# A change to a kernel

A Trainium2 kernel in raw Bass. Each change is traced through the code before it is run; then its result is given, and at the end why.

## The inputs

From the reference program:

~~~python
kernel_name = 'mk_gnn_resnorm_d4_gnn_r8_0f7d98'
~~~

The reference program's inputs, by name, type and shape:

~~~text
x: float32 [6250, 128]
src: int32 [100000]
dst: int32 [100000]
edge_type_8: int32 [100000]
edge_weight: float32 [100000]
node_type_8: int32 [6250]
L0_gnn_weights: float32 [4, 128, 128]
L1_gnn_w_comp_k: float32 [8, 4]
L1_gnn_w_basis_k: float32 [4, 16384]
L1_gnn_w_comp_q: float32 [8, 4]
L1_gnn_w_basis_q: float32 [4, 16384]
L1_gnn_w_comp_v: float32 [8, 4]
L1_gnn_w_basis_v: float32 [4, 16384]
L1_gnn_w_comp_a: float32 [8, 4]
L1_gnn_w_basis_a: float32 [4, 16384]
L1_gnn_relation_pri: float32 [8, 8]
L1_gnn_relation_att: float32 [8, 8, 16, 16]
L1_gnn_relation_msg: float32 [8, 8, 16, 16]
L1_gnn_loop_weight: float32 [128, 128]
L1_gnn_bias: float32 [128]
L2_gnn_W_l: float32 [128, 128]
L2_gnn_W_r: float32 [128, 128]
L2_gnn_att: float32 [4, 32]
L2_gnn_bias: float32 [128]
L3_gnn_Wq: float32 [128, 128]
L3_gnn_bq: float32 [128]
L3_gnn_Wk: float32 [128, 128]
L3_gnn_bk: float32 [128]
L3_gnn_Wv: float32 [128, 128]
L3_gnn_bv: float32 [128]
L3_gnn_Wo: float32 [128, 128]
L3_gnn_bo: float32 [128]
~~~

## The kernel

This version passes the check below. Parts that the changes do not touch are left out, as marked.

~~~python
from contextlib import ExitStack
import concourse.bass as bass
from concourse import mybir
ALU = mybir.AluOpType
ACT = mybir.ActivationFunctionType
AX = mybir.AxisListType
F32 = mybir.dt.float32
BF16 = mybir.dt.bfloat16
I32 = mybir.dt.int32
P = 128
N = 6250
E = 100000
D = 128
NBLK = -(-N // P)
# ... lines 15 to 18 left out
G = 4
# ... lines 20 to 23 left out
HIS = NBLK + 1
CH = -(-((E + NBLK * P - 1) // P) // (G * SLOTS)) * G * SLOTS
# ... lines 26 to 32 left out
WG = 8
WCH = WG * G
WINDOWS = GROUPS // WG
RING = 16
ROWS = 15
LAG = 14
NBD = NBLK + NBLK % 2
NPD = NBD * P
TQ = 104
QT = CH // TQ
SPARE = SLOTS * G
# ... lines 44 to 55 left out
def tools(nc, k, ctx, phase):
    def sb(name, shape, dt=F32):
        return ctx.enter_context(nc.sbuf_tensor(f"{phase}_{name}", shape, dt))
    def ps(name, shape, dt=F32):
        return ctx.enter_context(nc.psum_tensor(f"{phase}_{name}", shape, dt))
    def sem(name):
        semaphore = nc.alloc_semaphore(f"{phase}_{name}")
        k.semaphores.append(semaphore)
        return semaphore
# ... lines 65 to 90 left out
def load_blocks(nc, engine, chunk, count, most=NBLK - 1):
# ... lines 92 to 95 left out
def mark(nc, onehots, count, number):
    chunks, width = onehots.shape[1], onehots.shape[2]
    return nc.vector.tensor_tensor(
        onehots, count[:, 0:width].rearrange("p (a j) -> p a j", a=1).to_broadcast([P, chunks, width]),
        number.rearrange("p (g a) -> p g a", a=1).to_broadcast([P, chunks, width]), ALU.is_equal)
# ... lines 101 to 104 left out
def make_constants(nc, k):
    with ExitStack() as ctx:
        sb, ps, sem = tools(nc, k, ctx, "const")
# ... lines 108 to 122 left out
        @block.vector
        def _(dve):
# ... lines 125 to 130 stand in the diff
        raw = sb("raw", [P, len(fields) + 1, EC], I32)
        hi = sb("hi", [P, EC], I32)
# ... lines 133 to 135 left out
        step = sem("step")
# ... lines 137 to 163 left out
def prefill(nc, k, tables, name):
    with ExitStack() as ctx:
        sb, ps, sem = tools(nc, k, ctx, name)
        pad = sb("pad", [P, CH, 4])
        filled = sem("filled")
# ... lines 169 to 171 left out
        def _(dve):
            nc.vector.memset(pad[:, :, 0:1], -1.0)
            nc.vector.memset(pad[:, :, 1:4], 0.0).then_inc(filled, 1)
        @block.sync
        def _(sp):
            sp.wait_ge(filled, 1)
# ... lines 178 to 182 left out
def histogram(nc, k, keys, counts, name):
    with ExitStack() as ctx:
        sb, ps, sem = tools(nc, k, ctx, name)
        batch = 2 * G
        steps = EC // batch // 2
        oh_hi = sb("oh_hi", [P, 2, batch, HIS], BF16)
        oh_lo = sb("oh_lo", [P, 2, batch, P], BF16)
        zero = sb("zero", [P, P], BF16)
        total = ps("total", [HIS, P])
        onehots = sem("onehots")
# ... lines 193 to 196 left out
        def _(dve):
            nc.vector.memset(zero[:], 0.0).then_inc(zeroed, 1)
            with dve.Fori(0, steps) as i:
# ... lines 200 to 207 stand in the diff
        def _(pe):
            pe.sem_inc(summed, 2)
            pe.wait_ge(zeroed, 1)
            nc.tensor.matmul(total[:], zero[:, 0:HIS], zero[:], start=True, stop=False, skip_group_check=True)
            with pe.Fori(0, steps) as i:
                for b in range(2):
                    pe.wait_ge(onehots, i * 2 + b + 1)
# ... lines 215 to 218 left out
def place_blocks(nc, k, counts, first_place, o, name):
    with ExitStack() as ctx:
        sb, ps, sem = tools(nc, k, ctx, name)
        edges = sb("edges", [HIS, 1])
# ... lines 223 to 233 left out
        turned = ps("turned", [P, P])
# ... lines 235 to 286 left out
def scatter_edges(nc, k, rec, keys, first_place, table, name):
    with ExitStack() as ctx:
        sb, ps, sem = tools(nc, k, ctx, name)
        oh_hi = sb("oh_hi", [P, SLOTS, G, HIS], BF16)
        oh_lo = sb("oh_lo", [P, SLOTS, G, P], BF16)
        oh_hi_t = sb("oh_hi_t", [HIS, 2, G, P])
        next_sb = sb("next_sb", [HIS, 2, P])
# ... lines 294 to 296 left out
        earlier = sb("earlier", [P, 2, G])
# ... lines 298 to 304 stand in the diff
        onehots = sem("onehots")
# ... lines 306 to 318 left out
        def _(act):
            def turn_onehots(n, b):
                act.wait_ge(turned_ok, n + 1)
                act.wait_ge(looked, n * G + G)
                nc.scalar.copy(oh_hi_t[:, b, :, :], turned[:, b, 0:G, :]).then_inc(hi_t, 1)
            def a_round(i, first):
                for s in range(SLOTS):
# ... lines 326 to 328 left out
                    nc.scalar.copy(records[:, s, :, :], rec[:, bass.ds(i * SLOTS * G + s * G, G), :]).then_inc(taken, 1)
# ... lines 330 to 338 left out
        def _(pe):
# ... lines 340 to 346 left out
            pe.wait_ge(onehots, 1)
            turn_onehots(0)
            with pe.Fori(0, groups // SLOTS) as i:
                for s in range(SLOTS):
# ... lines 351 to 354 left out
                    for g in range(G):
# ... lines 356 to 360 left out
                        if g == 0:
                            pe.wait_ge(taken, n + 1)
                            pe.wait_ge(onehots, n + 2)
                            for h in range(G):
                                last = nc.tensor.transpose(keyrow[:, b, h, :],
                                                           records[:, s, h, 0:1].to_broadcast([P, P]), k.ident[:])
                            last.then_inc(rows, 1)
                            turn_onehots((s + 1) % SLOTS)
        @block.vector
# ... lines 370 to 377 stand in the diff
            def a_round(i, first):
# ... lines 379 to 413 left out
def read_order(nc, k, table, o, breaks, ints, floats, name):
    with ExitStack() as ctx:
        sb, ps, sem = tools(nc, k, ctx, name)
        lst = sb("lst", [TQ, QT, P * 4])
        prev = sb("prev", [TQ, QT, P * 4])
        starts = sb("starts", [TQ, QT, P])
# ... lines 420 to 426 stand in the diff
        turned_ok = sem("turned_ok")
# ... lines 428 to 430 left out
        def chunk_major(row):
            return table[row:row + NSLOT, :].rearrange("(q p e) f -> p q (e f)", q=QT, e=P)
        @block.sync
        def _(sp):
# ... lines 435 to 437 left out
            sp.dma_start(breaks[0:NSLOT].rearrange("(q p e) -> p q e", q=QT, e=P), breaks_sb[:]).then_inc(stored, 16)
# ... lines 439 to 441 left out
        def _(pe):
            pe.wait_ge(loaded, 32)
            for n, (f, _) in enumerate(fields):
# ... lines 445 to 451 stand in the diff
            pe.wait_ge(found, 1)
# ... lines 453 to 459 stand in the diff
        def _(dve):
# ... lines 461 to 465 left out
            dve.wait_ge(found, 1)
# ... lines 467 to 473 stand in the diff
                    nc.vector.tensor_tensor(dst, src, base, ALU.subtract).then_inc(done, 1)
                else:
                    nc.vector.tensor_copy(dst, src).then_inc(done, 1)
            dve.wait_ge(done, len(fields) + 1)
            nc.vector.memset(o.begins[0:1, 0:CH:WCH], 1.0)
# ... lines 479 to 481 left out
def hop(nc, k, o, table_in, table_out, name, tally=None, rank=None):
    with ExitStack() as ctx:
        sb, ps, sem = tools(nc, k, ctx, name)
        total = sb("total", [P, NBLK, D])
        odd = sb("odd", [P, NBLK, D])
        rows = sb("rows", [P, DEEP, G, D])
        weighted = sb("weighted", [P, SLOTS, G, P])
        sums = ps("sums", [P, 2, G, D])
        got = [sem(f"got{s}") for s in range(DEEP)]
        hot = sem("hot")
# ... lines 492 to 496 left out
        if tally is not None:
            tally_hi = sb("tally_hi", [P, 2, G, HIS], BF16)
            tally_lo = sb("tally_lo", [P, 2, G, P], BF16)
# ... lines 500 to 502 left out
            marked = sem("marked")
            tallied = sem("tallied")
        ranking = 0
        if rank is not None:
            keys, rec, first_place, places, at_column, groups = rank
            ranking = groups // (DEEP // 2)
            assert ranking * (DEEP // 2) == groups
            oh_hi = sb("oh_hi", [P, SLOTS, G, HIS], BF16)
            oh_lo = sb("oh_lo", [P, SLOTS, G, P], BF16)
            oh_hi_t = sb("oh_hi_t", [HIS, 2, G, P])
            next_sb = sb("next_sb", [HIS, 2, P])
            picked = sb("picked", [P, G, P])
            same = sb("same", [P, G, P])
            base = sb("base", [P, 2, G])
# ... lines 517 to 523 stand in the diff
            onehots = sem("onehots")
            turned_ok = sem("turned_ok")
# ... lines 526 to 541 left out
        if rank is not None:
            @block.scalar
            def _(act):
                def turn_onehots(r, b):
                    act.wait_ge(turned_ok, r + 1)
                    act.wait_ge(looked, r * G + G)
                    nc.scalar.copy(oh_hi_t[:, b, :, :], turned[:, b, 0:G, :]).then_inc(hi_t, 1)
# ... lines 549 to 577 left out
        def _(pe):
# ... lines 579 to 600 left out
            def a_round(i, first, ranks):
                for s in range(DEEP):
# ... lines 603 to 611 left out
                    if tally is not None:
                        pe.wait_ge(marked, n + 1)
# ... lines 614 to 624 left out
            if rank is not None:
# ... lines 626 to 628 left out
                pe.wait_ge(onehots, 1)
                for h in range(G):
                    last = nc.tensor.transpose(turned[:, 0, h, :], oh_hi[:, 0, h, :], k.identb[:])
                last.then_inc(turned_ok, 1)
            all_rounds(pe, a_round)
        @block.vector
        def _(dve):
# ... lines 636 to 642 stand in the diff
                blocks = load_blocks(nc, dve.engine, o.block[:, bass.ds(n * G, G)], G)
                dve.wait_ge(summed, n + SLOTS + 1)
                for g in range(G):
                    dve.wait_ge(added, n * G + g + 2 * G - 1)
                    here = (total, odd)[g % 2][:, bass.ds(blocks[g], 1), :]
# ... lines 648 to 655 stand in the diff
                dve.wait_ge(looked, r * G + G)
                rank_hot(r + 2, (s + 2) % SLOTS)
# ... lines 658 to 685 left out
            def a_round(i, first, ranks):
                for s in range(DEEP):
                    b = s % 2
                    n = i * DEEP + s
                    dve.wait_ge(summed, n + 1)
                    weigh(n, s % SLOTS)
# ... lines 692 to 699 stand in the diff
                        r = i * (DEEP // 2) + s // 2
# ... lines 701 to 729 left out
def softmax_pass(nc, k, o, index, table, row, head, values_at, spread, att, peaks, total, reload, name):
    heads = D // head
    strips = P // heads
    per = WCH // strips
    length = per * P
    at = D if values_at is not None else 0
    sums_of = heads * (2 if peaks else 1)
    width = at + sums_of
    ring = ROWS if values_at is not None else DEEP
    with ExitStack() as ctx:
        sb, ps, sem = tools(nc, k, ctx, name)
        rows = sb("rows", [P, ring, G, row])
        onehot = sb("onehot", [P, RING, G, P], BF16)
        onehot_t = sb("onehot_t", [P, 2, G, P])
        onehot_f = sb("onehot_f", [P, 2, G, P])
# ... lines 745 to 751 stand in the diff
        zero = sb("zero", [P, max(P, 2 * width)], BF16)
        of_head = sb("of_head", [P, heads])
        of_head_b = sb("of_head_b", [P, heads], BF16)
        of_strip = sb("of_strip", [P, strips])
# ... lines 756 to 763 left out
        carry = sb("carry", [heads, 1 + WINDOWS * strips])
        breaks_in = sb("breaks_in", [heads, 2 * strips])
        carry_back = sb("carry_back", [heads, strips + 1])
        first_place = sb("first_place", [heads, WINDOWS])
        first_hot = sb("first_hot", [heads, P])
# ... lines 769 to 779 stand in the diff
        hot = sem("hot")
        turned_ok = sem("turned_ok")
        copied = sem("copied")
        spread_ok = sem("spread_ok")
        bent = sem("bent")
        paired = sem("paired")
# ... lines 786 to 807 left out
        reloaded = sem("reloaded")
# ... lines 809 to 815 stand in the diff
        @block.sync
        def _(sp):
            for s in range(strips):
                sp.dma_start(brk[s * heads:(s + 1) * heads, :, :],
                             brk_h[s * length:s * length + NSLOT].rearrange("(a w l) -> a w l", a=1, l=WCH * P)
                             [:, :, 0:length + 1].to_broadcast([heads, WINDOWS, length + 1])).then_inc(loaded, 16)
# ... lines 822 to 827 left out
        def _(pool):
            for n in range(GROUPS):
                s = n % ring
                if n >= ring:
                    pool.wait_ge(weighed if at else scored, n - ring + 1)
# ... lines 833 to 839 left out
        def _(act):
            def window_of(t):
                return t // WG, t % WG * G
            for n in range(slots):
                m = n - LAG
                if n < GROUPS:
                    act.wait_ge(turned_ok, n + 1)
                    if n >= 2:
                        act.wait_ge(spread_ok, n - 1)
                    nc.scalar.copy(onehot_t[:, n % 2, :, :], turned[:, n % 2, 0:G, :]).then_inc(copied, 1)
                if att is not None and 0 <= n - 1 < GROUPS:
                    act.wait_ge(spread_ok, n)
# ... lines 852 to 858 stand in the diff
                    if m >= 2:
                        act.wait_ge(summed, m - 1)
                    if at:
                        act.wait_ge(raised, w + 1)
                        nc.scalar.copy(terms[:, m % 2, :, at:width], weights[:, w % 2, c:c + G, :])
                    nc.scalar.copy(onehot_f[:, m % 2, :, :], onehot[:, m % RING, :, :]).then_inc(widened, 1)
# ... lines 865 to 869 left out
                    nc.scalar.activation(factor[:], gap[:], ACT.Exp).then_inc(factored, 1)
# ... lines 871 to 877 stand in the diff
            pe.wait_ge(ready, 1)
            nc.tensor.transpose(small[0:heads, 0:P], of_head[:], k.ident[:])
            nc.tensor.matmul(small[0:heads, P:P + WINDOWS], k.ident[:, 0:1].to_broadcast([P, heads]),
                             o.place[:, 0:CH:WCH], start=True, stop=True).then_inc(made, 1)
            for n in range(slots):
                if n < GROUPS:
                    b = n % 2
                    pe.wait_ge(hot, n + 1)
                    if n >= 2:
                        pe.wait_ge(copied, n - 1)
                    for g in range(G):
                        last = nc.tensor.transpose(turned[:, b, g, :], onehot[:, n % RING, g, :], k.identb[:])
                    last.then_inc(turned_ok, 1)
                t = n - 1
                if 0 <= t < GROUPS:
                    b = t % 2
# ... lines 894 to 900 stand in the diff
                        last = nc.tensor.matmul(own[:, b, g, :], onehot_t[:, b, g, :], spread[:, bass.ds(blocks[g], 1), :],
                                                start=True, stop=(att is None))
                        if att is not None:
                            last = nc.tensor.matmul(own[:, b, g, :], k.ident[:], rows[:, t % ring, g, 0:D],
# ... lines 905 to 964 left out
        def _(dve):
            steps = [0]
            def step(ins):
                steps[0] += 1
                ins.then_inc(d, 1)
            def settled():
                dve.wait_ge(d, steps[0])
# ... lines 972 to 975 left out
                                    ALU.max).then_inc(ready, 1)
# ... lines 977 to 982 stand in the diff
                m = n - LAG
# ... lines 984 to 992 stand in the diff
                if n == 4:
                    dve.wait_ge(loaded, 16 * strips)
                    nc.vector.tensor_reduce(low[:, 0, :], brk[:, :, 0:length], AX.X, ALU.min)
                    step(nc.vector.tensor_reduce(low[:, 1, :], brk[:, :, 1:length + 1], AX.X, ALU.min))
                    settled()
# ... lines 998 to 1013 left out
                if 0 <= t < GROUPS:
                    b = t % 2
                    if att is None:
# ... lines 1017 to 1020 left out
                        nc.vector.tensor_tensor(pair[:, b, :, :], own[:, b, :, :], rows[:, t % ring, :, 0:D],
                                                ALU.mult).then_inc(paired, 1)
# ... lines 1023 to 1032 stand in the diff
                                                      ALU.add, ALU.max))
                if third is not None:
                    gaps = brk[:, third, :]
                    settled()
                    step(nc.vector.tensor_tensor_scan(forth2[:], gaps[:, 0:length], back[:], come[:, 0:1], ALU.add, ALU.max))
                if 0 <= t < GROUPS:
                    w, c = t // WG, t % WG * G
                    dve.wait_ge(paired, t + 1)
# ... lines 1041 to 1053 left out
                if second is not None:
                    here = slice(1 + second * strips, 1 + (second + 1) * strips)
# ... lines 1056 to 1068 left out
                if third is not None:
                    gaps = brk[:, third, :]
                    settled()
                    if third >= 1:
                        dve.wait_ge(turned_back, third)
                    nc.vector.tensor_tensor_scan(top[:, ::-1], gaps[:, 1:length + 1][:, ::-1], forth2[:, ::-1],
                                                 come[:, 1:2], ALU.add, ALU.max).then_inc(topped, 1)
# ... lines 1076 to 1082 stand in the diff
                        dve.wait_ge(summed, (w - 1) * WG)
                        if at:
# ... lines 1085 to 1092 left out
                if at and 0 <= m < GROUPS:
# ... lines 1094 to 1097 left out
                    nc.vector.tensor_tensor(
# ... lines 1099 to 1101 left out
                        .to_broadcast([P, G, heads, head]), ALU.mult).then_inc(weighed, 1)
# ... lines 1103 to 1121 left out
                if 0 <= m < GROUPS:
# ... lines 1123 to 1128 left out
                    here = total[:, bass.ds(at_block[0], G), :]
                    nc.vector.tensor_tensor(here, here, sums[:, :, 0:width], ALU.add).then_inc(added, 1)
                w = window(n, 15)
                if w is not None and w >= 1:
# ... lines 1133 to 1136 left out
                    here = total[:, bass.ds(at_block[0], 1), :].rearrange("p a f -> p (a f)")
                    if at:
                        mine = here[:, 0:D].rearrange("p (h f) -> p h f", h=heads)
# ... lines 1140 to 1144 left out
def weigh_and_sum(nc, k, o, index, table, spread, total, name):
    heads = 8
    row = 2 * D + heads
    with ExitStack() as ctx:
        sb, ps, sem = tools(nc, k, ctx, name)
        rows = sb("rows", [P, SLOTS, G, row])
        ring = sb("ring", [P, SLOTS, G], I32)
        onehot = sb("onehot", [P, 2, G, P], BF16)
        onehot_f = sb("onehot_f", [P, 2, G, P])
        onehot_t = sb("onehot_t", [P, 2, G, P], BF16)
        pair = sb("pair", [P, 2, G, D])
# ... lines 1156 to 1163 stand in the diff
        running = sem("running")
        hot_ok = sem("hot_ok")
        turned_ok = sem("turned_ok")
        copied = sem("copied")
# ... lines 1168 to 1173 stand in the diff
        added = sem("added")
        d = sem("d")
        block = ctx.enter_context(nc.Block())
        @block.scalar
        def _(act):
            def list_rows(n, s):
                act.wait_ge(weighed, n + 1)
                nc.scalar.copy(ring[:, s, :], index[:, bass.ds(n * G, G)]).then_inc(listed, 1)
            def take_onehots(n, b):
                act.wait_ge(turned_ok, n + 2)
                act.wait_ge(spread_ok, n + 1)
                nc.scalar.copy(onehot_t[:, b, :, :], turned[:, b, 0:G, :]).then_inc(copied, 1)
            def widen(n, b):
                act.wait_ge(summed, n + 1)
                nc.scalar.copy(onehot_f[:, b, :, :], onehot[:, b, :, :]).then_inc(widened, 1)
            act.sem_inc(copied, 2)
# ... lines 1190 to 1193 left out
            with act.Fori(0, ROUNDS) as i:
                for s in range(SLOTS):
# ... lines 1196 to 1199 left out
                    nc.scalar.activation(weight[:, b, :, :], score[:, b, :, :], ACT.Exp).then_inc(raised, 1)
# ... lines 1201 to 1213 left out
        def _(pe):
            def spread_own(n, b):
                blocks = load_blocks(nc, pe.engine, o.block[:, bass.ds(n * G, G)], G)
                pe.wait_ge(hot_ok, n + 1)
                pe.wait_ge(copied, n + 1)
# ... lines 1219 to 1221 left out
                pe.wait_ge(copied, n + 3)
# ... lines 1223 to 1244 left out
                    last.then_inc(summed, 1)
# ... lines 1246 to 1252 stand in the diff
                nc.vector.tensor_tensor(here, here, sums[:, b, g:g + 1, :], ALU.add).then_inc(added, 1)
# ... lines 1254 to 1259 stand in the diff
                    n = i * SLOTS + s
                    b = s % 2
                    adding = not (first and s < 2)
                    if adding:
                        blocks = load_blocks(nc, dve.engine, o.block[:, bass.ds(n * G - 2 * G, G)], G)
# ... lines 1265 to 1304 left out
HEADS1, HEADS2, HEADS3 = 8, 4, 8
PIECE = 10
PIECES = NBD // PIECE
assert PIECES * PIECE == NBD
BATCH = 5
BATCHES = NBD // BATCH
assert BATCHES * BATCH == NBD and BATCHES % 2 == 0
def in_steps(engine, step):
    count = [0]
# ... lines 1314 to 1318 left out
def at(n, value):
    return isinstance(n, int) and n == value
def turn_weights(nc, k, pairs, name):
    with ExitStack() as ctx:
        sb, ps, sem = tools(nc, k, ctx, name)
        w = sb("w", [P, len(pairs), D])
        turned = ps("turned", [P, 512])
# ... lines 1326 to 1343 left out
def load_all(nc, k, pairs, name):
    with ExitStack() as ctx:
        sb, ps, sem = tools(nc, k, ctx, name)
        loaded = sem("loaded")
        block = ctx.enter_context(nc.Block())
        @block.sync
        def _(sp):
            for out, source in pairs:
                sp.dma_start(out, source).then_inc(loaded, 16)
            sp.wait_ge(loaded, 16 * len(pairs))
def row_on_all(vector):
    return vector.rearrange("(a f) -> a f", a=1).to_broadcast([P, vector.shape[0]])
def split_parts(nc, k, source, spread, at, name, shared=None):
    width = source.shape[2]
    with ExitStack() as ctx:
        sb, ps, sem = tools(nc, k, ctx, name)
# ... lines 1360 to 1380 left out
def layernorm(nc, k, x, out, name, shared=None):
    with ExitStack() as ctx:
        sb, ps, sem = tools(nc, k, ctx, name)
# ... lines 1384 to 1387 left out
        scale = sb("scale", [P, NBD])
# ... lines 1389 to 1392 left out
        step = sem("step")
# ... lines 1394 to 1398 left out
        def _(dve):
            chain = in_steps(dve, step)
            dve.sem_inc(summed, 2)
            for n in range(PIECES):
                here = x[:, n * PIECE:(n + 1) * PIECE, :]
# ... lines 1404 to 1435 left out
def polynomial(nc, k, hops, weights, name, shared=None):
    with ExitStack() as ctx:
        sb, ps, sem = tools(nc, k, ctx, name)
# ... lines 1439 to 1441 left out
        turned = ps("turned", [P, 2, 4, P])
# ... lines 1443 to 1445 left out
        own = sem("own")
        turned_ok = sem("turned_ok")
        copied = sem("copied")
# ... lines 1449 to 1518 left out
        sb, ps, sem = tools(nc, k, ctx, name)
# ... lines 1520 to 1524 left out
        step = sem("step")
# ... lines 1526 to 1553 left out
def relation_weights(nc, k, att, msg, pri, att_sb, msg_sb, name, shared=None):
    head = D // HEADS1
    with ExitStack() as ctx:
        sb, ps, sem = tools(nc, k, ctx, name)
# ... lines 1558 to 1586 left out
def relation_tables(nc, k, bases, att_sb, msg_sb, mix, queries, table, name, shared=None):
    with ExitStack() as ctx:
        sb, ps, sem = tools(nc, k, ctx, name)
# ... lines 1590 to 1596 left out
        turned = ps("turned", [P, 4, P])
# ... lines 1598 to 1600 left out
        own = sem("own")
# ... lines 1602 to 1610 left out
        right = sem("right")
# ... lines 1612 to 1641 left out
            def step(n, b, saved):
                if not at(n, NBD - 1):
                    own_rows(n + 1, 1 - b)
                    take_turned(n + 1, 1 - b)
                if not at(n, 0):
                    take_rows(n - 1, 1 - b, saved)
                act.wait_ge(turned_kv, n + 1)
                nc.scalar.copy(kvt[:], turned[:, 2:4, :]).then_inc(kvt_ok, 1)
# ... lines 1650 to 1664 left out
            def step(n, b, saved):
                pe.wait_ge(xt_ok, n + 1)
                if not at(n, 0):
                    pe.wait_ge(mixed, n)
                for j in range(3):
                    nc.tensor.matmul(based[:, j, :, :], xt[:, b, :], w[:, j, :], start=True,
                                     stop=True).then_inc(based_ok, 1)
                if not at(n, 0):
                    pe.wait_ge(kvt_ok, n)
                if not at(n, NBD - 1):
                    turn_x(n + 1, 1 - b)
                if not at(n, 0):
                    if not at(n, 1):
                        pe.wait_ge(left, n - 1)
                        pe.wait_ge(right, n - 1)
                    relate()
                pe.wait_ge(mixed, n + 1)
                if not at(n, NBD - 1):
                    pe.wait_ge(xt_ok, n + 2)
                for j in range(2):
                    turn = nc.tensor.transpose(turned[:, 2 + j, :], kv[:, j, :], k.ident[:])
                turn.then_inc(turned_kv, 1)
# ... lines 1687 to 1701 left out
            def step(n, b, saved):
                for basis in range(BASES):
                    for j, out in enumerate((queries[:, bass.ds(n, 1), :], kv[:, 0:1, :], kv[:, 1:2, :])):
                        part = based[:, j:j + 1, basis, :]
                        by = mix[:, bass.ds(n, 1), j * BASES + basis:j * BASES + basis + 1].rearrange("p a b -> p (a b)")
                        if basis == 0:
                            dve.wait_ge(based_ok, n * 3 + 1 + j)
                            if j > 0 and not at(n, 0):
                                dve.wait_ge(turned_kv, n)
                            made = nc.vector.tensor_scalar(out, part, by, None, ALU.mult)
                        else:
                            dve.wait_ge(d, n * 12 + (basis - 1) * 3 + j + 1)
                            made = nc.vector.scalar_tensor_tensor(out=out, in0=part, scalar=by, in1=out,
                                                                  op0=ALU.mult, op1=ALU.add)
                        made.then_inc(d, 1)
                dve.wait_ge(d, n * 12 + 12)
                dve.sem_inc(mixed, 1)
                if not at(n, 0):
                    take_rows(n - 1, 1 - b, saved)
            in_blocks(dve, step)
            take_rows(NBD - 1, 1, 16 * (NBD // 2 - 1))
def relation_output(nc, k, total, base, loop_w, bias, mix, name):
    pairs = NBD // 2
    with ExitStack() as ctx:
        sb, ps, sem = tools(nc, k, ctx, name)
# ... lines 1727 to 1731 left out
        turned_sb = sb("turned_sb", [P, 2, 4, P])
# ... lines 1733 to 1739 stand in the diff
        own = sem("own")
        turned_ok = sem("turned_ok")
        copied = sem("copied")
        based_ok = sem("based_ok")
        weights = sem("weights")
# ... lines 1745 to 1748 left out
        def _(sp):
            sp.dma_start(w[:].rearrange("p (b o) -> p b o", b=BASES), base.rearrange("b (i o) -> i b o", o=D)).then_inc(loaded, 16)
            sp.dma_start(wl[:], loop_w).then_inc(loaded, 16)
            sp.dma_start(bias_row[:], row_on_all(bias)).then_inc(loaded, 16)
        @block.scalar
        def _(act):
            def own_rows(n, b):
# ... lines 1756 to 1758 left out
                nc.scalar.copy(inputs[:, b, 1, :, :], k.x[:, bass.ds(n * 2, 2), :]).then_inc(own, 1)
            def a_pair(n, b, last=False):
# ... lines 1761 to 1764 left out
                nc.scalar.copy(turned_sb[:, b, :, :], turned[:, b, :, :]).then_inc(copied, 1)
                act.wait_ge(done, n + 1)
                nc.scalar.copy(by[:, b, :, :], mix[:, bass.ds(n * 2, 2), 3 * BASES:4 * BASES]).then_inc(weights, 1)
# ... lines 1768 to 1800 left out
        def _(dve):
# ... lines 1802 to 1813 left out
            def a_pair(n, b):
# ... lines 1815 to 1829 left out
                here = k.x[:, bass.ds(n * 2, 2), :]
# ... lines 1831 to 1836 left out
def project(nc, k, source, w, bias, outputs, name):
    width = w.shape[1]
    with ExitStack() as ctx:
        sb, ps, sem = tools(nc, k, ctx, name)
# ... lines 1841 to 1843 left out
        turned = ps("turned", [P, 1024])
        product = ps("product", [P, 2, -(-BATCH * width // 512) * 512])
        own = sem("own")
        turned_ok = sem("turned_ok")
        copied = sem("copied")
# ... lines 1849 to 1930 left out
def self_scores(nc, k, left, right, att_row, scores, name):
    with ExitStack() as ctx:
        sb, ps, sem = tools(nc, k, ctx, name)
        pair = sb("pair", [P, PIECE, D])
        step = sem("step")
        block = ctx.enter_context(nc.Block())
        @block.vector
        def _(dve):
            chain = in_steps(dve, step)
            for n in range(PIECES):
                here = slice(n * PIECE, (n + 1) * PIECE)
                flat = pair[:].rearrange("p b f -> p (b f)")
# ... lines 1943 to 1949 left out
def attention_output(nc, k, total, loops, left_table, bias, name):
    with ExitStack() as ctx:
        sb, ps, sem = tools(nc, k, ctx, name)
# ... lines 1953 to 1961 left out
        step = sem("step")
# ... lines 1963 to 1973 left out
        def _(dve):
            chain = in_steps(dve, step)
            edge_sum = total[:, 0:NBLK, D:D + HEADS2]
            own = loops[:, 0:NBLK, :]
# ... lines 1978 to 2003 left out
        sb, ps, sem = tools(nc, k, ctx, name)
        rows = sb("rows", [P, NBLK, D + HEADS3])
        rden = sb("rden", [P, NBLK, HEADS3])
        step = sem("step")
# ... lines 2008 to 2028 left out
        sb, ps, sem = tools(nc, k, ctx, name)
# ... lines 2030 to 2047 left out
        sb, ps, sem = tools(nc, k, ctx, name)
# ... lines 2049 to 2059 left out
        sb, ps, sem = tools(nc, k, ctx, name)
# ... lines 2061 to 2065 left out
def graph_network(nc, a, out):
    k = Shared()
    k.semaphores = []
    with ExitStack() as ctx:
        def sb(name, shape, dt=F32):
            return ctx.enter_context(nc.sbuf_tensor(f"k_{name}", shape, dt))
# ... lines 2072 to 2074 left out
        k.identb = sb("identb", [P, P], BF16)
        k.before = sb("before", [P, P])
# ... lines 2077 to 2082 stand in the diff
        for o, n in ((by_src, "src"), (by_dst, "dst")):
            o.place = sb(f"{n}_place", [P, CH + SPARE])
# ... lines 2085 to 2090 left out
        by_dst.typed = sb("dst_typed", [P, CH + SPARE], I32)
# ... lines 2092 to 2094 left out
        left_table = dram("left_table", [NPD, D])
# ... lines 2096 to 2100 left out
        def sort_edges(o, n, rec, keys, counts, ints, floats):
            with ExitStack() as sort:
                o.block_base = sort.enter_context(nc.sbuf_tensor(f"{n}_block_base", [P, CH], F32))
                first_place = sort.enter_context(nc.sbuf_tensor(f"{n}_first_place", [HIS, P], F32))
# ... lines 2105 to 2107 left out
        with ExitStack() as sort:
            by_dst.block_base = sort.enter_context(nc.sbuf_tensor("dst_block_base", [P, CH], F32))
            by_src.weight = sort.enter_context(nc.sbuf_tensor("src_weight", [P, CH + SPARE], F32))
            rec = sort.enter_context(nc.sbuf_tensor("rec", [P, EC, 4], F32))
            places = sort.enter_context(nc.sbuf_tensor("dst_places", [P, EC], I32))
            with ExitStack() as unsorted:
                keys = unsorted.enter_context(nc.sbuf_tensor("keys", [P, 2, CH], F32))
# ... lines 2115 to 2120 left out
                first_place = unsorted.enter_context(nc.sbuf_tensor("dst_first_place", [HIS, P], F32))
                hop(nc, k, by_src, a["x"], hops[0][0:NP, :], "hop0", (keys, counts))
                place_blocks(nc, k, counts, first_place, by_dst, "dst_base")
                free_semaphores(nc, k)
                first_half = 100
                hop(nc, k, by_src, hops[0][0:NP, :], hops[1][0:NP, :], "hop1", None,
                    (keys, rec, first_place, places, 0, first_half))
# ... lines 2128 to 2133 stand in the diff
                att_sb = tmp("att", [P, TYPES, D])
                msg_sb = tmp("msg", [P, TYPES, D])
                queries = tmp("queries", [P, NBD, D])
                shared = dense.enter_context(nc.Block())
                scatter_ranked(nc, k, shared, rec, places, by_dst.sorted, "dst_scatter")
# ... lines 2139 to 2157 left out
        with ExitStack() as layer:
            total = layer.enter_context(nc.sbuf_tensor("l1_total", [P, NBLK - 1 + G, D + HEADS1], F32))
# ... lines 2160 to 2165 left out
        with ExitStack() as layer:
            right = layer.enter_context(nc.sbuf_tensor("l2_right", [P, NBD, D], F32))
# ... lines 2168 to 2187 stand in the diff
        free_semaphores(nc, k)
        with ExitStack() as layer:
            with ExitStack() as softmax:
                total = softmax.enter_context(nc.sbuf_tensor("l3_softmax_sums", [P, NBLK - 1 + G, 2 * HEADS3], F32))
                queries = softmax.enter_context(nc.sbuf_tensor("l3_queries", [P, NBD, D], F32))
                with ExitStack() as dense:
                    def tmp(name, shape, dt=F32):
                        return dense.enter_context(nc.sbuf_tensor(f"l3_{name}", shape, dt))
# ... lines 2196 to 2215 left out
            total = layer.enter_context(nc.sbuf_tensor("l3_total", [P, NBD, D], F32))
            with ExitStack() as second:
                spread = second.enter_context(nc.sbuf_tensor("l3_spread_k", [P, NBD, 3, D], BF16))
                with ExitStack() as dense:
                    keys = dense.enter_context(nc.sbuf_tensor("l3_keys", [P, NBD, D], F32))
# ... lines 2221 to 2245 left out
~~~

## The check

Each version is built for the chip and then run in the instruction-level simulator with its race detector on. The run must end, and the outputs must be finite and agree with the reference within bounds. A version can fail by a data race, a semaphore race, a deadlock, NaN or inf, wrong values, a read of memory that it has not written, or a refusal by the build. The simulator fills memory that was never written with NaN and refuses most reads of bytes that still belong to an earlier tile.

## Change 1, to the kernel above

~~~diff
--- before.py
+++ after.py
@@ -125,6 +125,7 @@
             dve.wait_ge(made, 1)
             nc.vector.tensor_copy(k.identb[:], k.ident[:])
             nc.vector.tensor_copy(k.countb[:], k.count[:])
+            nc.vector.tensor_copy(k.numbers, k.count[:])
 def load_edges(nc, k, key, fields, rec, keys, prepare):
     with ExitStack() as ctx:
         sb, ps, sem = tools(nc, k, ctx, prepare)
@@ -200,8 +201,8 @@
                 for b in range(2):
                     dve.wait_ge(summed, i * 2 + b + 1)
                     here = bass.ds(i * 2 * batch + b * batch, batch)
-                    mark(nc, oh_hi[:, b, :, :], k.count, keys[:, 0, here])
-                    mark(nc, oh_lo[:, b, :, :], k.count, keys[:, 1, here]).then_inc(onehots, 1)
+                    mark(nc, oh_hi[:, b, :, :], k.numbers, keys[:, 0, here])
+                    mark(nc, oh_lo[:, b, :, :], k.numbers, keys[:, 1, here]).then_inc(onehots, 1)
             dve.wait_ge(summed, 2 * steps + 2)
             nc.vector.tensor_copy(counts[:], total[:])
         @block.tensor
@@ -298,7 +299,7 @@
         places = sb("places", [P, SLOTS, G], I32)
         records = sb("records", [P, SLOTS, G, 4])
         next_ps = ps("next_ps", [HIS, 512])
-        turned = ps("turned", [HIS, 2, 2 * G, P], BF16)
+        turned = ps("turned", [HIS, 2, G, P], BF16)
         nexts = ps("nexts", [P, 2, G, P])
         keyrow = ps("keyrow", [P, 2, G, P])
         taken = sem("taken")
@@ -370,8 +371,8 @@
         def _(dve):
             def hot(n, s):
                 here = bass.ds(n * G, G)
-                mark(nc, oh_hi[:, s, :, :], k.count, keys[:, 0, here])
-                mark(nc, oh_lo[:, s, :, :], k.count, keys[:, 1, here]).then_inc(onehots, 1)
+                mark(nc, oh_hi[:, s, :, :], k.numbers, keys[:, 0, here])
+                mark(nc, oh_lo[:, s, :, :], k.numbers, keys[:, 1, here]).then_inc(onehots, 1)
             dve.sem_inc(ranked, 2)
             hot(0, 0)
             hot(1, 1)
@@ -420,7 +421,7 @@
         breaks_sb = sb("breaks_sb", [TQ, QT, P], BF16)
         end = sb("end", [1, P], BF16)
         fields = [(0, o.place)] + ints + floats
-        turned = ps("turned", [P, 8, 512])
+        turned = ps("turned", [P, 4, 512])
         loaded = sem("loaded")
         found = sem("found")
         flagged = sem("flagged")
@@ -445,7 +446,7 @@
                 if n >= 2:
                     pe.wait_ge(done, n - 1)
                 for q in range(QT):
-                    last = nc.tensor.transpose(turned[:, 4 * (n % 2) + q // 4, (q % 4) * TQ:(q % 4 + 1) * TQ],
+                    last = nc.tensor.transpose(turned[:, 2 * (n % 2) + q // 4, (q % 4) * TQ:(q % 4 + 1) * TQ],
                                                lst[:, q, :].rearrange("p (e f) -> p f e", f=4)[:, f, :],
                                                k.ident[0:TQ, 0:TQ])
                 last.then_inc(turned_ok, 1)
@@ -453,7 +454,7 @@
             n = len(fields)
             pe.wait_ge(done, n - 1)
             for q in range(QT):
-                last = nc.tensor.transpose(turned[:, 4 * (n % 2) + q // 4, (q % 4) * TQ:(q % 4 + 1) * TQ],
+                last = nc.tensor.transpose(turned[:, 2 * (n % 2) + q // 4, (q % 4) * TQ:(q % 4 + 1) * TQ],
                                            starts[:, q, :], k.ident[0:TQ, 0:TQ])
             last.then_inc(turned_ok, 1)
         @block.vector
@@ -467,7 +468,7 @@
             nc.vector.tensor_scalar(breaks_sb[:], starts[:], -BIG, None, ALU.mult).then_inc(flagged, 2)
             for n, (f, out) in enumerate(fields + [(None, o.begins)]):
                 dve.wait_ge(turned_ok, n + 1)
-                src = turned[:, 4 * (n % 2):4 * (n % 2) + QT // 4, 0:4 * TQ]
+                src = turned[:, 2 * (n % 2):2 * (n % 2) + QT // 4, 0:4 * TQ]
                 dst = out[:, 0:CH].rearrange("p (a c) -> p a c", a=QT // 4)
                 if n == 0:
                     base = o.block_base[:].rearrange("p (a c) -> p a c", a=QT // 4)
@@ -517,7 +518,7 @@
             earlier = sb("earlier", [P, 2, G])
             column = sb("column", [P, 2, G])
             next_ps = ps("next_ps", [HIS, 512])
-            turned = ps("turned", [HIS, 2, 2 * G, P], BF16)
+            turned = ps("turned", [HIS, 2, G, P], BF16)
             nexts = ps("nexts", [P, 2, G, P])
             keyrow = ps("keyrow", [P, G, P])
             taken = sem("taken")
@@ -636,7 +637,7 @@
             def weigh(n, s):
                 for g in range(G):
                     c = bass.ds(n * G + g, 1)
-                    last = nc.vector.tensor_scalar(weighted[:, s, g, :], k.count[:], o.place[:, c], o.weight[:, c],
+                    last = nc.vector.tensor_scalar(weighted[:, s, g, :], k.numbers, o.place[:, c], o.weight[:, c],
                                                    ALU.is_equal, ALU.mult)
                 last.then_inc(hot, 1)
             def add(n, b):
@@ -648,8 +649,8 @@
                     nc.vector.tensor_tensor(here, here, sums[:, b, g:g + 1, :], ALU.add).then_inc(added, 1)
             def rank_hot(r, s):
                 here = bass.ds(at_column + r * G, G)
-                mark(nc, oh_hi[:, s, :, :], k.count, keys[:, 0, here])
-                mark(nc, oh_lo[:, s, :, :], k.count, keys[:, 1, here]).then_inc(onehots, 1)
+                mark(nc, oh_hi[:, s, :, :], k.numbers, keys[:, 0, here])
+                mark(nc, oh_lo[:, s, :, :], k.numbers, keys[:, 1, here]).then_inc(onehots, 1)
             def rank_same(r, s):
                 b = s % 2
                 dve.wait_ge(ranked, r + 1)
@@ -692,8 +693,8 @@
                     if tally is not None:
                         dve.wait_ge(tallied, n + 1)
                         group = bass.ds(n * G, G)
-                        mark(nc, tally_hi[:, b, :, :], k.count, tally[0][:, 0, group])
-                        mark(nc, tally_lo[:, b, :, :], k.count, tally[0][:, 1, group]).then_inc(marked, 1)
+                        mark(nc, tally_hi[:, b, :, :], k.numbers, tally[0][:, 0, group])
+                        mark(nc, tally_lo[:, b, :, :], k.numbers, tally[0][:, 1, group]).then_inc(marked, 1)
                     if not (first and s < 2):
                         add(n - 2, b)
                     if ranks:
@@ -745,7 +746,6 @@
         pair = sb("pair", [P, 2, G, D])
         terms = sb("terms", [P, 2, G, width]) if at else None
         scores = sb("scores", [P, 2, per, strips, heads])
-        weights = sb("weights", [P, 2, WCH, sums_of])
         brk = sb("brk", [P, WINDOWS, length + 1], BF16)
         low = sb("low", [P, 2, WINDOWS])
         flags = sb("flags", [P, 2, WINDOWS, strips], BF16)
@@ -769,11 +769,14 @@
         gap = sb("gap", [heads, 1])
         factor = sb("factor", [heads, 1])
         change = sb("change", [heads, sums_of])
-        turned = ps("turned", [P, 2, 2 * G, P], BF16)
+        turned = ps("turned", [P, 2, G, P], BF16)
         own = ps("own", [P, 2, G, D])
         sums = ps("sums", [P, G, 256])
         line = ps("line", [P, 2, length])
-        small = ps("small", [P, 512])
+        weights = ps("weights", [P, 2, WCH, sums_of]) if at else sb("weights", [P, 2, WCH, sums_of])
+        bank = ps("bank", [P, 512])
+        numbers, small = bank[:, 0:P], bank[:, P:]
+        att_at = 6 * strips + sums_of
         got = [sem(f"got{s}") for s in range(ring)]
         running = sem("running")
         loaded = sem("loaded")
@@ -809,7 +812,6 @@
         block = ctx.enter_context(nc.Block())
         slots = GROUPS + LAG + 2
         brk_h = o.breaks
-        low_at, high_at = (0, 4 * strips)
         def window(n, r):
             w, rest = divmod(n - r, WG)
             return w if rest == 0 and 0 <= w < WINDOWS else None
@@ -852,7 +854,7 @@
                     if n >= 3:
                         act.wait_ge(scored, n - 2)
                     b = (n - 1) % 2
-                    nc.scalar.copy(pair[:, b, :, :], own[:, b, :, :]).then_inc(bent, 1)
+                    nc.scalar.activation(pair[:, b, :, :], own[:, b, :, :], ACT.Relu, scale=0.8).then_inc(bent, 1)
                 if 0 <= m < GROUPS:
                     w, c = window_of(m)
                     act.wait_ge(hot, m + 1)
@@ -871,7 +873,7 @@
                 w = window(n, 13)
                 if w is not None:
                     act.wait_ge(lowered, w + 1)
-                    mine = weights[:, w % 2, :, 0:heads]
+                    mine = weights[:, w % 2, 0:WCH, 0:heads]
                     nc.scalar.activation(mine, mine, ACT.Exp).then_inc(raised, 1)
         @block.tensor
         def _(pe):
@@ -894,7 +896,7 @@
                     blocks = load_blocks(nc, pe.engine, o.block[:, t * G:(t + 1) * G], G)
                     pe.wait_ge(copied, t + 1)
                     if t >= 2:
-                        pe.wait_ge(bent if att is not None else paired, t - 1)
+                        pe.wait_ge(paired, t - 1)
                     if att is not None:
                         pe.wait_ge(got[t % ring], (t // ring + 1) * 16 * G)
                     for g in range(G):
@@ -977,6 +979,8 @@
             nc.vector.memset(zero[:], 0.0)
             nc.vector.memset(carry[:, 0:1], -BIG)
             nc.vector.memset(carry_back[:, strips:strips + 1], -BIG)
+            step(nc.vector.tensor_copy(numbers, k.count[:]))
+            settled()
             for n in range(slots + 1):
                 first, second, third, fourth = window(n, 10), window(n, 11), window(n, 12), window(n, 13)
                 t = n - 2
@@ -984,9 +988,11 @@
                 if n < GROUPS:
                     if n >= RING:
                         dve.wait_ge(widened, n - RING + 1)
-                    mark(nc, onehot[:, n % RING, :, :], k.count, o.place[:, n * G:(n + 1) * G]).then_inc(hot, 1)
+                    mark(nc, onehot[:, n % RING, :, :], numbers, o.place[:, n * G:(n + 1) * G]).then_inc(hot, 1)
                 if n == 0:
                     nc.vector.memset(total[:], 0.0)
+                    if att is not None:
+                        nc.vector.tensor_copy(small[:, att_at:att_at + D], att)
                     dve.wait_ge(made, 1)
                     nc.vector.tensor_copy(head_rows[:], small[0:heads, 0:P])
                     step(nc.vector.tensor_copy(first_place[:], small[0:heads, P:P + WINDOWS]))
@@ -1023,10 +1029,12 @@
                     else:
                         dve.wait_ge(bent, t + 1)
                         flat = pair[:, b, :, :].rearrange("p g f -> p (g f)")
-                        step(nc.vector.scalar_tensor_tensor(out=flat, in0=flat, scalar=0.2, in1=flat, op0=ALU.mult,
-                                                            op1=ALU.max))
+                        step(nc.vector.scalar_tensor_tensor(out=flat, in0=own[:, b, :, :].rearrange("p g f -> p (g f)"),
+                                                            scalar=0.2, in1=flat, op0=ALU.mult, op1=ALU.add))
                         settled()
-                        nc.vector.tensor_tensor(flat, flat, att, ALU.mult).then_inc(paired, 1)
+                        nc.vector.tensor_tensor(pair[:, b, :, :], pair[:, b, :, :],
+                                                small[:, att_at:att_at + D].rearrange("p (a f) -> p a f", a=1)
+                                                .to_broadcast([P, G, D]), ALU.mult).then_inc(paired, 1)
                 if first is not None:
                     settled()
                     step(nc.vector.tensor_tensor_scan(back[:, ::-1], gaps[:, 1:length + 1][:, ::-1], forth[:, ::-1], -BIG,
@@ -1076,7 +1084,7 @@
                 if fourth is not None:
                     w = fourth
                     both = scores[:, w % 2, :, :, :]
-                    out = weights[:, w % 2, :, :].rearrange("p (s t) h -> p t s h", t=per)
+                    out = weights[:, w % 2, 0:WCH, :].rearrange("p (s t) h -> p t s h", t=per)
                     peak = line[:, 1, :].rearrange("p (t s h) -> p t s h", t=per, h=heads)
                     dve.wait_ge(turned_back, w + 1)
                     if w >= 2:
@@ -1156,8 +1164,9 @@
         score = sb("score", [P, 2, G, heads])
         weight = sb("weight", [P, 2, G, heads])
         terms = sb("terms", [P, 2, G, D])
-        turned = ps("turned", [P, 2, 2 * G, P], BF16)
+        turned = ps("turned", [P, 2, G, P], BF16)
         own = ps("own", [P, 2, G, D])
+        numbers = ps("numbers", [P, 512])[:, 0:P]
         sums = ps("sums", [P, 2, G, D])
         listed = sem("listed")
         got = [sem(f"got{s}") for s in range(SLOTS)]
@@ -1168,6 +1177,7 @@
         widened = sem("widened")
         spread_ok = sem("spread_ok")
         lowered = sem("lowered")
+        filled = sem("filled")
         raised = sem("raised")
         weighed = sem("weighed")
         summed = sem("summed")
@@ -1246,7 +1256,7 @@
         @block.vector
         def _(dve):
             def hot(n, b):
-                mark(nc, onehot[:, b, :, :], k.count, o.place[:, bass.ds(n * G, G)]).then_inc(hot_ok, 1)
+                mark(nc, onehot[:, b, :, :], numbers, o.place[:, bass.ds(n * G, G)]).then_inc(hot_ok, 1)
             def add(n, b, blocks, g):
                 dve.wait_ge(added, n * G + g + 2 * G)
                 here = total[:, bass.ds(blocks[g], 1), :]
@@ -1254,6 +1264,8 @@
             dve.sem_inc(added, 2 * G - 1)
             dve.sem_inc(weighed, SLOTS)
             nc.vector.memset(total[:], 0.0).then_inc(added, 1)
+            nc.vector.tensor_copy(numbers, k.count[:]).then_inc(filled, 1)
+            dve.wait_ge(filled, 1)
             hot(0, 0)
             def a_round(i, first):
                 for s in range(SLOTS):
@@ -1733,7 +1745,7 @@
         mixed = sb("mixed", [P, 2, 2, D])
         turned = ps("turned", [P, 2, 4, P])
         based = ps("based", [P, 2, 2, BASES, D])
-        looped = ps("looped", [P, 2, 512])
+        looped = ps("looped", [P, 2, 2 * D])
         loaded = sem("loaded")
         normed = sem("normed")
         step = sem("step")
@@ -2077,6 +2089,8 @@
         k.count = sb("count", [P, P])
         k.countb = sb("countb", [P, P], BF16)
         k.ones = sb("ones", [P, P])
+        sorting = ctx.enter_context(ExitStack())
+        k.numbers = sorting.enter_context(nc.psum_tensor("k_numbers", [P, 512], F32))[:, 0:P]
         k.x = sb("x", [P, NBD, D])
         mix = sb("mix", [P, NBD, 4 * BASES])
         by_src, by_dst = Order(), Order()
@@ -2128,6 +2142,7 @@
                 hop(nc, k, by_src, hops[1][0:NP, :], hops[2][0:NP, :], "hop2", None,
                     (keys, rec, first_place, places, first_half * G, EC // G - first_half))
                 free_semaphores(nc, k)
+            sorting.close()
             with ExitStack() as dense:
                 def tmp(name, shape, dt=F32):
                     return dense.enter_context(nc.sbuf_tensor(f"l1_{name}", shape, dt))
@@ -2168,20 +2183,17 @@
             loop_scores = layer.enter_context(nc.sbuf_tensor("l2_loop_scores", [P, NBD, HEADS2], F32))
             total = layer.enter_context(nc.sbuf_tensor("l2_total", [P, NBLK - 1 + G, D + 2 * HEADS2], F32))
             with ExitStack() as edges:
-                att_rows = edges.enter_context(nc.sbuf_tensor("l2_att_rows", [P, G * D], F32))
+                att_row = edges.enter_context(nc.sbuf_tensor("l2_att_row", [P, D], F32))
                 with ExitStack() as dense:
-                    att_row = dense.enter_context(nc.sbuf_tensor("l2_att_row", [P, D], F32))
                     w = dense.enter_context(nc.sbuf_tensor("l2_w", [P, 2 * D], F32))
                     left = dense.enter_context(nc.sbuf_tensor("l2_left", [P, NBD, D], F32))
-                    load_all(nc, k, [(att_row[:], row_on_all(a["L2_gnn_att"].rearrange("h f -> (h f)")))]
-                             + [(att_rows[:, g * D:(g + 1) * D], row_on_all(a["L2_gnn_att"].rearrange("h f -> (h f)")))
-                                for g in range(G)], "l2_att_in")
+                    load_all(nc, k, [(att_row[:], row_on_all(a["L2_gnn_att"].rearrange("h f -> (h f)")))], "l2_att_in")
                     turn_weights(nc, k, [(w[:, 0:D], a["L2_gnn_W_l"]), (w[:, D:2 * D], a["L2_gnn_W_r"])], "l2_turn")
                     project(nc, k, k.x, w[:], None, [(0, D, 1.0, left, False), (D, 2 * D, 1.0, right, False)],
                             "l2_project")
                     load_all(nc, k, [(left_table.rearrange("(b p) f -> p b f", p=P), left[:])], "l2_store")
                     self_scores(nc, k, left, right, att_row[:], loop_scores, "l2_self")
-                softmax_pass(nc, k, by_dst, by_dst.other, left_table, D, D // HEADS2, 0, right, att_rows[:], True, total,
+                softmax_pass(nc, k, by_dst, by_dst.other, left_table, D, D // HEADS2, 0, right, att_row[:], True, total,
                              None, "l2_pass")
             attention_output(nc, k, total, loop_scores, left_table, a["L2_gnn_bias"], "l2_out")
         layernorm(nc, k, k.x, None, "norm2")
~~~

### Trace

1. Hunks in order.
- `make_constants`: added DVE copy of `k.count` into `k.numbers`, a PSUM view.
- `histogram`: `mark` reads `k.numbers`.
- `scatter_edges`: `turned` goes from `[HIS, 2, 2 * G, P]` to `[HIS, 2, G, P]` BF16, and `hot` reads `k.numbers`.
- `read_order`: `turned` has 4 rows of 512 instead of 8, with stride `2 * (n % 2)`.
- `hop`: `turned` halves; `weigh`, `rank_hot` and the tally marks read `k.numbers`.
- `softmax_pass`: `turned` halves, `weights` moves to PSUM when `at`, `bank` holds `numbers` and `small`, `att` moves into `small`, `low_at, high_at` go, the leaky step is rewritten, and PE waits `paired` instead of `bent`.
- `weigh_and_sum`: `turned` halves, with a new PSUM `numbers` and semaphore `filled`.
- `relation_output`: `looped` becomes `[P, 2, 2 * D]`.
- `graph_network`: `k.numbers` lives in `sorting`, closed after hop2; `att_rows` becomes `att_row`.

2. Sizes. NBLK = 49; (100000 + 6272 - 1) // 128 = 830. With SLOTS = 4 (its line is left out) CH would be 832, GROUPS 208, WINDOWS 26 and QT 8. Only QT and WINDOWS matter below, and only for fitting.

3. `read_order`: q runs 0..7, so `q // 4` is 0 or 1. Rows are 0..1 for even n and 2..3 for odd n; the source slice `2 * (n % 2):2 * (n % 2) + QT // 4` takes the same two rows. Each row is 512 * 4 = 2048 bytes, one bank, so the two parities keep separate banks. Closed by the index.

4. Banks in a ranking hop: `k.numbers` 1, `sums` 2 * 4 * 128 * 4 = 4096 bytes, 2 banks; `next_ps` 1; `turned` 2 * 4 * 128 * 2 = 2048, 1; `nexts` 2; `keyrow` 1. That is 8 of 8, so it fits if nothing left out adds one. In `softmax_pass` at L1 (heads 8, strips 16, per 2): `turned` 1, `own` 2, `sums` 2, `line` 2 * 256 * 4 = 2048, 1; `weights` 2 * 32 * 8 * 4 = 2048, 1; `bank` 1. Again 8.

5. Operands. `mark` has one PSUM input (`numbers`) and one SBUF input. The new `scalar_tensor_tensor` takes `own` from PSUM and `flat` from SBUF. The multiply takes `pair` from SBUF and `small` from PSUM. The Trainium skill's PSUM page allows VectorE one PSUM tensor input, so each is legal. `numbers` and `weights` are F32, so PSUM writes are 4-byte.

6. Arithmetic: 0.8 * relu(x) + 0.2 * x is x for x > 0 and 0.2x otherwise, the old maximum. DVE now reads `own` last, and PE waits `paired, t - 1` before reusing that parity. PE at n has t = n - 1 and needs groups through n - 3 paired; DVE pairs group n - 3 at its iteration n - 1, from `bent` n - 2. No cycle arises.

7. `att` placement at L2: heads 4, strips 32, sums_of 8, so `att_at` = 200 and the end is 328, within the 384 columns of `small`. The early writes are 0:128 and 128:154, disjoint in bytes. `small` uses in the left-out lines are not visible. Whether `low_at` is named there is not visible either.

8. Does halving `turned` in `softmax_pass` keep the two parities apart? Before, one parity was 2 * G * P * 2 = 2048 bytes, exactly a bank, with only `0:G` read. Now a parity is 4 * 128 * 2 = 1024 bytes, so two parities make 2048 bytes. With one bank for the tile, parity 0 and parity 1 lie in the same bank, on all partitions.

Run PE and ACT. n = 0: PE waits `hot` 1, writes `turned[:, 0]`, `turned_ok` = 1. ACT waits `turned_ok` 1 and starts `nc.scalar.copy(onehot_t[:, n % 2, :, :], turned[:, n % 2, 0:G, :])`. PE's `t` is -1, so it goes to n = 1: it waits `hot` 2, skips `if n >= 2`, and transposes into `turned[:, 1]`. Its wait `copied, t + 1` = 1 stands later in iteration 1, after the transposes. Nothing makes PE's write of parity 1 wait for ACT's read of parity 0. `hot` 2 comes from DVE, whose mark for n = 1 is not tied to that copy by the printed waits.

n = 100: PE waits `copied` 99, meaning copies 0..98 are done, and writes parity 0. ACT may be copying number 99 from parity 1: it needs only `turned_ok` 100, already given, and `spread_ok` 98. The wait `copied, t + 1` = 100 again follows the transposes. n = 207 is the same with 206. Hence a TensorE write and a ScalarE read of one bank and quadrant are unordered on every trip.

9. The bytes differ, but that does not save it. The Trainium skill's PSUM page says two engines in one bank and quadrant at once are not arbitrated, even at disjoint columns, and that guarding must go by bank. The check counts a PSUM bank conflict among races.

10. The shared `bank` repeats this. PE after `ready` writes `small[0:heads, 0:P]`, while DVE, having incremented `ready`, continues to `step(nc.vector.tensor_copy(numbers, k.count[:]))`. `settled()` waits only on DVE's own `d`. At n = 0 the mark reads `numbers`, and `tensor_copy(small[:, att_at:att_at + D], att)` writes, both before `dve.wait_ge(made, 1)`. All of these touch PE's bank without order.

11. `weights` in PSUM: ACT copies `weights[:, w % 2, c:c + G, :]` into `terms` during window w, while DVE fills or uses weights in the same bank; `raised` orders one window's exp before reading, but different windows' halves share the 2048 bytes. The left-out lines decide how often these overlap, but step 8 does not need them.

12. Does the kernel elsewhere order by bank? In `relation_tables`, `turned` is `[P, 4, P]` F32, one bank, and PE waits `kvt_ok, n` before `turn_x(n + 1, ...)`, and `xt_ok, n + 2` before transposing into `turned[:, 2 + j, :]`. Those waits cover the other half of that bank, consistent with step 9. The halved `looped` and the ranking `turned` raise the same question; their deciding waits are partly left out.

13. Weighing: legality, indices, values and the semaphore counts seen hold. The unordered same-bank accesses in `softmax_pass` (step 8's transposes against ACT's copies, step 10's start) follow from printed lines on every schedule's ordering graph. A missing name or lack of space would come earlier, but no printed line shows one. The forecast is a data race in the form of a PSUM bank conflict; the main doubt is how strictly disjoint columns in one bank are judged.

Verdict before the run: it fails with a data race (chance of passing: 17 in 100).

### Result

The version failed with a data race.

~~~text
PsumBankConflict: PSUM bank conflict (core 0): DVE WRITE(l1_pass_bank) and the earlier PE WRITE(l1_pass_bank) both use PSUM bank 7, partitions 0-31, and nothing orders them: the earlier instruction is PE instruction #11374 and engine DVE is only synchronized with PE instructions through #11373.
Prior Instruction I-25151 :  PE Matmult wait:S[l1_pass_ready]>=1 out=[dt.float32@l1_pass_bank_set+128:[[512, 8], [1, 128]]] in=[dt.float32@k_ident_set:[[128, 128], [1, 128]], dt.float32@l1_pass_of_head_set:[[8, 128], [1, 8]]] start_tensor_calc=True stop_tensor_calc=True is_transpose=True tile_size=(128, 32) tile_position=(0, 0) 
Current Instruction I-43690 : DVE TensorCopy out=[dt.float32@l1_pass_bank_set:[[512, 128], [1, 128]]] in=[dt.float32@k_count_set:[[128, 128], [1, 128]]]  update:S[l1_pass_d]++1
~~~

## Trying a fix

Step 10 found this: I-25151 is PE's `small` write, at offset 128 of `l1_pass_bank`; I-43690 is DVE's `numbers` copy, in bank 7. DVE has seen PE only through #11373, not #11374. Steps 8 and 11 hold the same slip; `looped` likely shares it.

~~~diff
--- before.py
+++ after.py
@@ -774,8 +774,8 @@
         sums = ps("sums", [P, G, 256])
         line = ps("line", [P, 2, length])
-        weights = ps("weights", [P, 2, WCH, sums_of]) if at else sb("weights", [P, 2, WCH, sums_of])
+        small = ps("small", [P, 512])
+        weights = sb("weights", [P, 2, WCH, sums_of])
         bank = ps("bank", [P, 512])
-        numbers, small = bank[:, 0:P], bank[:, P:]
-        att_at = 6 * strips + sums_of
+        numbers, att_in = bank[:, 0:P], bank[:, P:P + D]
         got = [sem(f"got{s}") for s in range(ring)]
         running = sem("running")
@@ -886,6 +886,6 @@
                     b = n % 2
                     pe.wait_ge(hot, n + 1)
-                    if n >= 2:
-                        pe.wait_ge(copied, n - 1)
+                    if n >= 1:
+                        pe.wait_ge(copied, n)
                     for g in range(G):
                         last = nc.tensor.transpose(turned[:, b, g, :], onehot[:, n % RING, g, :], k.identb[:])
@@ -993,5 +993,5 @@
                     nc.vector.memset(total[:], 0.0)
                     if att is not None:
-                        nc.vector.tensor_copy(small[:, att_at:att_at + D], att)
+                        nc.vector.tensor_copy(att_in, att)
                     dve.wait_ge(made, 1)
                     nc.vector.tensor_copy(head_rows[:], small[0:heads, 0:P])
@@ -1034,5 +1034,5 @@
                         settled()
                         nc.vector.tensor_tensor(pair[:, b, :, :], pair[:, b, :, :],
-                                                small[:, att_at:att_at + D].rearrange("p (a f) -> p a f", a=1)
+                                                att_in.rearrange("p (a f) -> p a f", a=1)
                                                 .to_broadcast([P, G, D]), ALU.mult).then_inc(paired, 1)
                 if first is not None:
@@ -1165,5 +1165,5 @@
         weight = sb("weight", [P, 2, G, heads])
         terms = sb("terms", [P, 2, G, D])
-        turned = ps("turned", [P, 2, G, P], BF16)
+        turned = ps("turned", [P, 2, 2 * G, P], BF16)
         own = ps("own", [P, 2, G, D])
         numbers = ps("numbers", [P, 512])[:, 0:P]
@@ -1746,5 +1746,5 @@
         turned = ps("turned", [P, 2, 4, P])
         based = ps("based", [P, 2, 2, BASES, D])
-        looped = ps("looped", [P, 2, 2 * D])
+        looped = ps("looped", [P, 2, 512])
         loaded = sem("loaded")
         normed = sem("normed")
~~~

`bank` becomes private to DVE, `small` gets its own bank, and `weights` returns to SBUF at its old size, so `softmax_pass` needs exactly eight banks. PE already waited for `copied` n before spreading group n - 1; taking that wait before the transposes adds no cycle. `weigh_and_sum` needs seven banks. The remaining risks are a left-out use of a shared bank and a hidden fault in the new leaky arithmetic. A pass is likely. Chance of passing: 82 in 100.

The patched version passed the check.

The run confirms that the patched kernel passes the check; it was not run on a chip. The reported fault is cured, since PE's `small` and DVE's `numbers` now have separate banks. The patch gives up `weights` in PSUM, and PE's transposes of one group no longer overlap ACT's copy of the one before. The larger `looped` rests on a guess at left-out lines, and no run tested it or the larger last `turned` alone.

## Why change 1 failed

The rule is the Trainium skill's PSUM page's, and the check applies it: two engines that use one bank and quadrant need an order between them, whatever the columns.

Before the change `small` was a 512-column tile of its own, the marks read `k.count` from SBUF, and DVE read `small` after `dve.wait_ge(made, 1)`.

A chip can be harmed: the page reports `PSUM_COLLISION` and mostly dropped writes when such accesses overlap. That overlap was not run.

The trace in hindsight. Step 10 decided it, naming the reported pair, and step 13 put step 8 beside it. No printed wait orders step 8's pair, but no message names it either, and no run tested it alone; the patched version orders it with `pe.wait_ge(copied, n)`. Step 11's sharing is gone with `weights` in SBUF.

False: step 8's "on every trip", since PE's trip 0 precedes the first copy and `turned_ok` 1 orders it. Also step 2's "Only QT and WINDOWS matter below", since step 8's last trip 207 uses GROUPS = 208. Step 13 claims too much where it says that step 8's accesses follow from printed lines on every ordering graph: PE's lines 905 to 964 and parts of DVE's loop are left out, and a wait there that rests on ACT's `widened` could order the later trips. The try's "Steps 8 and 11 hold the same slip" is likewise not shown by a run.

Steps 2, 4, 7, 8, 11 and 12 leaned on left-out lines. The bank number in the message fits step 4's eight banks at L1. Step 12's question has half an answer: the ranking `turned` stayed halved and passed the check, while `looped` went back to its old size, so the halved one was never run to its use.

To carry over. When two uses are packed into one PSUM bank, check every pair of engines touching that bank in a common quadrant for an order between them, disjoint columns included. Start with what an engine does between its own increment and its next wait on the other engine.
